# A change to a kernel

A Trainium2 kernel in raw Bass. Each change is traced through the code before it is run; then its result is given, and at the end why.

## The inputs

The reference program's inputs, by name, type and shape:

~~~text
x: float32 [2, 1024, 256]
cond_1024: float32 [2, 256]
L0_cond_gate_w: float32 [768, 4]
L0_cond_gate_b: float32 [4]
L0_cond_time_w: float32 [256, 8]
L0_cond_time_b: float32 [8]
L0_cond_ew1: float32 [4, 256, 1024]
L0_cond_eb1: float32 [4, 1024]
L0_cond_ew2: float32 [4, 1024, 256]
L0_cond_eb2: float32 [4, 256]
L0_cond_sw1: float32 [256, 1024]
L0_cond_sb1: float32 [1024]
L0_cond_sw2: float32 [1024, 256]
L0_cond_sb2: float32 [256]
L1_cond_W_z: float32 [256, 256]
L1_cond_U_z: float32 [256, 256]
L1_cond_C_z: float32 [256, 256]
L1_cond_b_z: float32 [256]
L1_cond_W_r: float32 [256, 256]
L1_cond_U_r: float32 [256, 256]
L1_cond_C_r: float32 [256, 256]
L1_cond_b_r: float32 [256]
L1_cond_W: float32 [256, 256]
L1_cond_U: float32 [256, 256]
L1_cond_C: float32 [256, 256]
L1_cond_b: float32 [256]
~~~

## The kernel

This version passes the check below. Parts that the changes do not touch are left out, as marked.

~~~python
from contextlib import ExitStack
import numpy as np
import concourse.bass as bass
from concourse import mybir
ALU = mybir.AluOpType
ACT = mybir.ActivationFunctionType
AX = mybir.AxisListType
F32 = mybir.dt.float32
F16 = mybir.dt.float16
BF16 = mybir.dt.bfloat16
I32 = mybir.dt.int32
P = 128
GATES = 3
R, Z, C = range(GATES)
GAIN = 2.0 ** 12
# ... lines 16 to 23 stand in the diff
H_FILL = 20
# ... lines 25 to 30 stand in the diff
    B, T, D = x.shape
    E, _, H = ew1.shape
    BR = E + 1
    KC = D // P
    CT = TOKENS
    CH = T // CT
    COLS = CT * B
    REGION = KC * COLS
    HT = H // P
# ... lines 40 to 42 left out
    XT = T // P
    THIRD = T // 3
    assert KC == 2 and B == 2 and D == 2 * P and 2 * REGION == RANK and E == 4
# ... lines 46 to 49 left out
    MASKED = {1: (THIRD, 2 * THIRD), 2: (0, THIRD)}
    def token_ranges(c, e):
        lo, hi = MASKED.get(e, (0, 0))
        cuts = sorted({0, CT, *(min(max(v - c * CT, 0), CT) for v in (lo, hi))})
        return [(a, b, not lo <= c * CT + a < hi) for a, b in zip(cuts, cuts[1:])]
    FIRST_BRANCHES = [e for e in (0, 1, 3, 4, 2) if any(on for *_, on in token_ranges(0, e))]
    TILES = [[(e, j) for e in (FIRST_BRANCHES if c == 0 else range(BR)) for j in range(HT)] for c in range(CH)]
    TILE0 = [sum(map(len, TILES[:c])) for c in range(CH + 1)]
    SCALED = {}
    for c in range(CH):
        n_scaled = 0 if c < 2 else SCALED[TILE0[c] - 1]
        for i, (e, j) in enumerate(TILES[c]):
            n_scaled += e < E
            SCALED[TILE0[c] + i] = n_scaled
# ... lines 64 to 70 stand in the diff
            units += [(UP, i, 0), *([(IDLE, i, 0)] if i < LAG else []), (UP, i, 1)]
        if i == LAG:
            units += [(BIAS, 0, 0), (BIAS, 0, 1)]
        if i >= LAG:
            units += [(DOWN, i - LAG, 0), (DOWN, i - LAG, 1)]
    for t in range(CT):
        for w in range(2):
            while units and len(SIDE[t, w]) < places(t, w):
# ... lines 79 to 97 left out
    ROW_B1, ROW_BG, ROW_COND = 0, BR * HT, BR * HT + GATES * KC
    ROWS = ROW_COND + B * KC
    ctx = ExitStack()
    with ctx:
# ... lines 102 to 105 left out
        def sem(name):
            return ctx.enter_context(nc.semaphore(name))
        x_rows = sb("x_rows", [P, XT, B, D])
        feat = sb("feat", [P, KC, T * B])
        expert_w = sb("expert_w", [P, BR, B])
        nothing = sb("nothing", [P, B])
        branch_rows = sb("branch_rows", [P, T * B])
        branch_w = sb("branch_w", [BR, B])
        mask_rows = sb("mask_rows", [BR, T])
        bias2_rows = sb("bias2_rows", [P, D])
        up_w = sb("up_w", [P, BR, KC, H])
        down_w = sb("down_w", [P, BR, HT, D])
        hidden = sb("hidden", [P, TILES_HELD, COLS])
        small_rows = sb("small_rows", [P, P])
        small_cols = sb("small_cols", [P, ROWS])
        wx = sb("wx", [P, GATES, KC, D])
        uf = sb("uf", [P, GATES, KC, D])
# ... lines 123 to 125 left out
        gate_bias = sb("gate_bias", [P, GATES, KC, B])
        out_feat = sb("out_feat", [P, 2, KC, SC])
        out_rows = sb("out_rows", [SC, 2, D])
        ident = sb("ident", [P, P])
        ident16 = sb("ident16", [P, P], BF16)
        ones = sb("ones", [P, P])
        gate_w_sb = sb("gate_w_sb", [P, 3, KC, E])
        time_w_sb = sb("time_w_sb", [P, KC, 2 * E])
        bias_row = sb("bias_row", [1, 3 * E])
        umax = sb("umax", [P, 1])
# ... lines 136 to 142 left out
        agg = sb("agg", [P, 3, KC, B])
        cond_tanh = sb("cond_tanh", [P, B * KC])
        cond_silu = sb("cond_silu", [P, B * KC])
# ... lines 146 to 151 left out
        before = sb("before", [B, E, E])
        rank = sb("rank", [B, E])
        picked = sb("picked", [B, BR])
        spread = sb("spread", [B, BR, B])
        keep_warm = sb("keep_warm", [P, RANK], BF16)
# ... lines 157 to 168 left out
        gate_ps = [pb("r_ps"), pb("z_ps"), pb("c_ps")]
        rc_tanh_ps = pb("rc_tanh_ps")
        z_tanh_ps = pb("z_tanh_ps")
        up_ps = [pb("up0_ps"), pb("up1_ps")]
        y_ps = pb("y_ps")
# ... lines 174 to 179 left out
        gain = lambda g: 2.0 * GAIN if g == C else GAIN
        gate_v = [g[:, :].rearrange("p (r m t b) -> p r m t b", r=2, m=KC, b=B) for g in gate_ps]
        x_in = [sem(f"x_in{i}") for i in range(XT // 2)]
        small_in = sem("small_in")
        gate_in = sem("gate_in")
        u_in_sem = sem("u_in_sem")
        wx_in = sem("wx_in")
        cond_mats_in = sem("cond_mats_in")
        up_in = [sem(f"up_in{e}") for e in range(BR)]
        down_in = [sem(f"down_in{e}") for e in range(BR)]
        warm_made = sem("warm_made")
        ident_made = sem("ident_made")
        pool_chain = sem("pool_chain")
        x_turned = sem("x_turned")
        x_copied = sem("x_copied")
        rows_turned = sem("rows_turned")
        cols_copied = sem("cols_copied")
        setup_chain = sem("setup_chain")
        umax_local = sem("umax_local")
# ... lines 199 to 202 left out
        wx_scaled = sem("wx_scaled")
        gbias_summed = sem("gbias_summed")
        gbias_made = sem("gbias_made")
        silu_tanh = sem("silu_tanh")
        silu_made = sem("silu_made")
        agg_made = sem("agg_made")
        logits_made = sem("logits_made")
        logits_shifted = sem("logits_shifted")
        exp_made = sem("exp_made")
        spread_made = sem("spread_made")
        weights_shared = sem("weights_shared")
        expert_w_made = sem("expert_w_made")
        rows_made = sem("rows_made")
        banks_marked = sem("banks_marked")
        rows_cleared = sem("rows_cleared")
        up_done = sem("up_done")
        gelu_done = sem("gelu_done")
# ... lines 220 to 225 stand in the diff
        z_summed = sem("z_summed")
        act_done = sem("act_done")
        part_ready = sem("part_ready")
        blended = sem("blended")
        body_added = sem("body_added")
# ... lines 231 to 236 left out
        block = ctx.enter_context(nc.Block())
        def scale_tile(engine, c, n, e, done):
            some = token_ranges(c, e)
            for a, b, on in some:
                cols = hidden[:, n % TILES_HELD, a * B:b * B].rearrange("p (t b) -> p t b", b=B)
# ... lines 242 to 250 stand in the diff
                                 ).then_inc(x_in[i], 16)
            def load_mats(to, some, done):
                for g in range(GATES):
                    sp.dma_start(to[:, g, :, :], some[g].rearrange("(k p) n -> p k n", p=P)).then_inc(done, 16)
            def load_up(e):
                w1 = ew1[e, :, :] if e < E else sw1
                sp.dma_start(up_w[:, e, :, :], w1.rearrange("(k p) n -> p k n", p=P)).then_inc(up_in[e], 16)
            def load_down(e):
# ... lines 259 to 273 stand in the diff
                    load_up(e)
                    load_down(e)
            for n in range(CH * BODIES):
                sp.wait_ge(turned_copied, n + 1)
                for b in range(B):
                    sp.dma_start(out[b, n * STEPS:(n + 1) * STEPS, :], out_rows[b:SC:B, n % 2, :]
                                 ).then_inc(out_written[n % 2], 16)
            for i in range(2):
                sp.wait_ge(out_written[i], CH * BODIES // 2 * B * 16)
        @block.gpsimd
        def _(pool):
            pool.memset(ones[:, :], 1.0).then_inc(ident_made, 1)
            pool.memset(ident[:, :], 0.0).then_inc(pool_chain, 1)
            pool.wait_ge(pool_chain, 1)
            pool.affine_select(out=ident[:, :], in_=ident[:, :], compare_op=ALU.not_equal, fill=1.0,
                               base=0, pattern=[[-1, P]], channel_multiplier=1).then_inc(ident_made, 1)
            pool.wait_ge(ident_made, 2)
            pool.tensor_copy(ident16[:, :], ident[:, :]).then_inc(ident_made, 1)
            pool.memset(bias2_rows[:, :], 0.0).then_inc(rows_cleared, 1)
            pool.memset(branch_rows[:, :], 0.0).then_inc(rows_cleared, 1)
            pool.wait_ge(umax_local, 1)
# ... lines 295 to 297 left out
            for c in range(1, CH):
                for i, (e, _) in enumerate(TILES[c]):
                    n = TILE0[c] + i
                    if e < E:
                        pool.wait_ge(gelu_done, n + 1)
                        scale_tile(pool, c, n, e, scaled)
        @block.scalar
        def _(act):
            act.dma_start(small_rows[ROW_B1:ROW_B1 + E * HT, :],
                          eb1.rearrange("e (t p) -> (e t) p", p=P)).then_inc(small_in, 16)
            act.dma_start(small_rows[ROW_B1 + E * HT:ROW_B1 + BR * HT, :],
                          sb1.rearrange("(t p) -> t p", p=P)).then_inc(small_in, 16)
            for g in range(GATES):
                act.dma_start(small_rows[ROW_BG + g * KC:ROW_BG + (g + 1) * KC, :],
# ... lines 312 to 336 stand in the diff
                if n >= TILES_HELD:
# ... lines 338 to 344 stand in the diff
                if g == Z:
                    act.wait_ge(z_summed, s + 1)
                    before_tanh = z_sum[:, :].rearrange("p (m b) -> p m b", b=B)
                else:
                    act.wait_ge(preact, s * GATES + g + 1)
                    before_tanh = gate_v[g][:, c % 2, :, t, :]
                act.activation((tanh_r, tanh_z, c_now)[g].rearrange("p (m b) -> p m b", b=B), before_tanh,
                               ACT.Tanh, scale=0.5 / GAIN).then_inc(act_done, 1)
            def copy_rows(n):
                act.wait_ge(turned, n + 1)
# ... lines 355 to 370 stand in the diff
                gate_tanh(s, Z)
                gate_tanh(s, C)
                if c < CH - 1:
                    for i in GELU_STEP.get(t, ()):
# ... lines 375 to 380 left out
        def _(dve):
            chain = [0]
            def link(ins):
                chain[0] += 1
                ins.then_inc(setup_chain, 1)
                dve.wait_ge(setup_chain, chain[0])
            dve.memset(keep_warm[:, :], 1.0).then_inc(warm_made, 1)
# ... lines 388 to 392 left out
            dve.memset(h_cur[:, :, :], 0.0).then_inc(part_ready, PARTS_STEP)
            dve.memset(blend[:, :], 0.0)
            link(dve.memset(picked[:, :], 1.0))
            dve.memset(half_h[:, :], 0.0).then_inc(blended, BLEND_STEP)
# ... lines 397 to 412 stand in the diff
                    feat[:, :, lo * B:hi * B].rearrange("p k (t b) -> p k b t", b=B), AX.X, ALU.add)
            link(last)
            flat = agg[:, :, :, :].rearrange("p s k b -> p s (k b)")
            dve.tensor_tensor(seg_part[:, :, 0], seg_part[:, :, 0], seg_part[:, :, 1], ALU.add)
            dve.tensor_tensor(seg_part[:, :, 2], seg_part[:, :, 2], seg_part[:, :, 3], ALU.add)
            link(dve.tensor_reduce(seg_part[:, :, 7], seg_part[:, :, 4:7], AX.X, ALU.add))
            dve.tensor_tensor(flat[:, 1, :], seg_part[:, :, 0], seg_part[:, :, 7], ALU.add)
            link(dve.tensor_tensor(flat[:, 2, :], seg_part[:, :, 2], seg_part[:, :, 7], ALU.add))
            link(dve.tensor_tensor(flat[:, 0, :], flat[:, 1, :], seg_part[:, :, 2], ALU.add))
            dve.tensor_scalar(flat[:, 0, :], flat[:, 0, :], 1.0 / T, None, ALU.mult)
            dve.tensor_scalar(flat[:, 1:3, :], flat[:, 1:3, :], 1.0 / (T - THIRD), None,
                              ALU.mult).then_inc(agg_made, 1)
            dve.wait_ge(logits_made, 1)
            link(dve.tensor_copy(modul[:, :], y_ps[0:B, 64:64 + 2 * E]))
            link(dve.tensor_scalar(modul[:, 0:E], modul[:, 0:E], 1.0, None, ALU.add))
            link(dve.tensor_tensor(logit[:, :], y_ps[0:B, 64 + 2 * E:64 + 3 * E], modul[:, 0:E], ALU.mult))
            link(dve.tensor_tensor(logit[:, :], logit[:, :], modul[:, E:2 * E], ALU.add))
# ... lines 430 to 435 stand in the diff
            link(dve.tensor_scalar(score[:, :], score[:, :], small[:, 2:3], None, ALU.mult))
            s_j = score[:, :].unsqueeze(1).broadcast_to([B, E, E])
            s_e = score[:, :].unsqueeze(2).broadcast_to([B, E, E])
            dve.tensor_tensor(above[:, :, :], s_j, s_e, ALU.is_gt)
            link(dve.tensor_tensor(equal[:, :, :], s_j, s_e, ALU.is_equal))
            link(dve.tensor_tensor(equal[:, :, :], equal[:, :, :], before[:, :, :], ALU.mult))
            link(dve.tensor_tensor(above[:, :, :], above[:, :, :], equal[:, :, :], ALU.add))
            link(dve.tensor_reduce(rank[:, :], above[:, :, :], AX.X, ALU.add))
            link(dve.scalar_tensor_tensor(picked[:, 0:E], rank[:, :], 1.5, score[:, :], ALU.is_lt, ALU.mult))
            link(dve.tensor_reduce(small[:, 3:4], picked[:, 0:E], AX.X, ALU.add))
            link(dve.tensor_scalar(small[:, 3:4], small[:, 3:4], 1e-8, None, ALU.add))
            link(dve.reciprocal(small[:, 4:5], small[:, 3:4]))
            link(dve.tensor_scalar(picked[:, 0:E], picked[:, 0:E], small[:, 4:5], None, ALU.mult))
# ... lines 449 to 454 stand in the diff
                            ).then_inc(expert_w_made, 1)
            dve.wait_ge(expert_w_made, 1)
            dve.wait_ge(gate_in, 16 * 7)
            def make_rows(lo, hi):
                return dve.tensor_tensor(
                    branch_rows[0:BR, lo * B:hi * B].rearrange("e (t b) -> e t b", b=B),
                    mask_rows[:, lo:hi].unsqueeze(2).broadcast_to([BR, hi - lo, B]),
                    branch_w[:, :].unsqueeze(1).broadcast_to([BR, hi - lo, B]), ALU.mult)
            dve.wait_ge(rows_cleared, 2)
            make_rows(0, CT).then_inc(rows_made, 1)
            def scale_first(lo, hi):
                for i in range(lo, hi):
                    e, _ = TILES[0][i]
                    if e < E:
# ... lines 469 to 486 stand in the diff
            link(dve.reciprocal(w_scale[:, :], w_scale[:, :]))
            link(dve.tensor_scalar(w_scale[:, :], w_scale[:, :], 2.0 ** 14, GAIN * 2.0 ** -6, ALU.mult, ALU.min))
            link(dve.tensor_scalar(w_scale[:, :], w_scale[:, :], GAIN * 2.0 ** -14, None, ALU.max))
            link(dve.reciprocal(half_s[:, 0:1], w_scale[:, :]))
            link(dve.tensor_scalar(half_s[:, 0:1], half_s[:, 0:1], 0.5 * GAIN, None, ALU.mult))
            dve.tensor_copy(half_s[:, 1:ST], half_s[:, 0:1].broadcast_to([P, ST - 1]))
            dve.tensor_scalar(h_unscale[:, :], w_scale[:, :], 1.0 / GAIN, None, ALU.mult)
            def seed(c, g, m):
                dve.tensor_copy(gate_v[g][:, c % 2, m, :, :],
                                gate_bias[:, g, m, :].unsqueeze(1).broadcast_to([P, CT, B])).then_inc(seeded, 1)
            def mats(w, g):
                return w[:, g, :, :].rearrange("p k n -> p (k n)")
# ... lines 499 to 526 stand in the diff
                if c == CH - 1:
                    return
                if (t, window) in SEEDS:
                    seed(c + 1, *SEEDS[t, window])
                if t == RESIDUAL_STEP:
                    residual(c + 1, window)
# ... lines 533 to 541 left out
            for s in range(T):
                c, t = divmod(s, CT)
                parts = s * PARTS_STEP
                dve.wait_ge(act_done, s * GATES + R + 1)
# ... lines 546 to 548 left out
                dve.wait_ge(preact, s * GATES + Z + 1)
                here = gate_v[Z][:, c % 2, :, :, :]
                if t == 0:
                    dve.tensor_copy(sq(z_sum[:, :]), here[:, :, 0, :]).then_inc(z_summed, 1)
                else:
                    dve.tensor_reduce(sq(z_sum[:, :]), here[:, :, t - 1:t + 1, :].rearrange("p m t b -> p m b t"),
                                      AX.X, ALU.add).then_inc(z_summed, 1)
                dve.wait_ge(part_ready, parts + PARTS_STEP + P_HIGH)
                if extras(s) == 0:
                    dve.wait_ge(act_done, s * GATES + R + 1)
# ... lines 559 to 562 left out
                dve.memset(here[:, :, t, :], 0.0).then_inc(part_ready, 1)
                dve.wait_ge(act_done, s * GATES + Z + 1)
# ... lines 565 to 570 left out
                dve.wait_ge(act_done, s * GATES + C + 1)
# ... lines 572 to 577 left out
                dve.tensor_scalar(half_h[:, :], h_now, -0.5, None, ALU.mult).then_inc(blended, 1)
# ... lines 579 to 581 left out
                last = dve.scalar_tensor_tensor(
                    out_feat[:, body % 2, :, row * B:(row + 1) * B], sq(h_now), h_unscale[:, :],
                    feat[:, :, s * B:(s + 1) * B], ALU.mult, ALU.add)
                if row == STEPS - 1:
                    last.then_inc(body_added, 1)
                if t < CT - 1:
                    side(c, t + 1, 0)
        @block.tensor
        def _(pe):
            mm = pe.matmul
            def idle(columns, bank=0, start=False):
                mm(up_ps[bank][:, IDLE_AT:IDLE_AT + columns], ident16[:, :], keep_warm[:, 0:columns],
                   start=start, stop=True, skip_group_check=True)
# ... lines 595 to 603 stand in the diff
                    pe.wait_ge(x_copied, i - 1)
                for k in range(KC):
                    for b in range(B):
                        at = (k * B + b) * P
# ... lines 608 to 626 stand in the diff
                    at = (g * KC + m) * B
                    for k in range(KC):
# ... lines 629 to 634 stand in the diff
                n = TILE0[c] + i
# ... lines 636 to 644 stand in the diff
                    last.then_inc(up_done, 1)
            def down(c, i, m):
                e, j = TILES[c][i]
                n = TILE0[c] + i
                if m == 0:
                    if c <= 1 and j == 0:
                        pe.wait_ge(down_in[e], 16)
                    if e == E:
                        pe.wait_ge(gelu_done, n + 1)
                    elif c == 0:
# ... lines 655 to 727 stand in the diff
            LOW_PRODUCTS = [(m, k, u_high) for m in range(KC) for k in range(KC)]
            def load(g, product):
                m, k, w = product
                pe.ldweights(w[:, g, k, m * P:(m + 1) * P])
# ... lines 732 to 737 left out
            def recur(s, g, low, product, last_of_sum=False, loaded=False):
                m, k, w = product
                c, t = divmod(s, CT)
                at = (c % 2) * REGION + m * COLS + t * B
                width = B if last_of_sum else min(FILL if g == C else H_FILL, RANK - at)
                if g == C:
# ... lines 744 to 753 left out
            def recur_two(s, product, last_of_sum):
                m, k, w = product
                c, t = divmod(s, CT)
                at = (c % 2) * REGION + m * COLS + (t - 1) * B
                width = 2 * B if last_of_sum else min(H_FILL, RANK - at)
                return mm(gate_ps[Z][:, at:at + width], w[:, Z, k, m * P:(m + 1) * P],
                          h_two[:, 0:width // B, k * B:(k + 1) * B], start=False, stop=last_of_sum,
                          skip_group_check=True)
            def side(c, t, window):
                for what, *of in SIDE[t, window]:
                    if what == TURN:
                        n = c * BODIES + t // STEPS
                        if n > 0:
                            pe.wait_ge(blended, (c * CT + t + 1) * BLEND_STEP + 2)
                            if n > 1:
                                pe.wait_ge(turned_copied, n - 1)
                            turn_body(n - 1)
                    elif what == IDLE:
                        if c < CH - 1:
                            idle(IDLE_FILL[window], (TILE0[c + 1] + of[0]) % 2)
                    elif c < CH - 1:
                        i, k = of[0], of[1]
                        if what == UP:
                            up(c + 1, i, k)
                        elif what == DOWN:
                            down(c + 1, i, k)
                        elif what == BIAS:
                            output_bias(c + 1, k)
                        else:
                            g, m, k = of
                            if m == 0 and k == 0:
                                pe.wait_ge(feat_ready, (c + 2) * KC)
                                pe.wait_ge(seeded, (c + 2) * GATES * KC)
                            if g == Z and k == 0:
                                pe.wait_ge(part_ready, (c * CT + t + 1) * PARTS_STEP + Z_CLEAR)
                            project(c + 1, g, m, k)
                real = 0 if c == CH - 1 else sum(what != TURN for what, *_ in SIDE[t, window])
                turning = (t, window) in TURNS
                if real == 0 or c == CH - 1:
                    for _ in range(1 + window - turning):
                        idle(IDLE_FILL[window])
# ... lines 795 to 800 stand in the diff
                for product in HIGH_PRODUCTS[1:]:
                    recur(s, R, False, product)
                load(R, LOW_PRODUCTS[0])
                pe.wait_ge(part_ready, parts + H_LOW)
                recur(s, R, True, LOW_PRODUCTS[0], loaded=True)
                for product in LOW_PRODUCTS[1:]:
                    last = recur(s, R, True, product, product is LOW_PRODUCTS[-1])
                last.then_inc(preact, 1)
                for product in MID_PRODUCTS:
                    recur(s, Z, False, product)
                if t == 0:
                    for product in LOW_PRODUCTS:
                        recur(s, Z, False, product)
                    for product in LOW_PRODUCTS:
                        last = recur(s, Z, True, product, product is LOW_PRODUCTS[-1])
                else:
                    pe.wait_ge(part_ready, parts + H_HIGH16)
                    for product in LOW_PRODUCTS:
                        last = recur_two(s, product, product is LOW_PRODUCTS[-1])
                last.then_inc(preact, 1)
# ... lines 821 to 831 left out
                for product in LOW_PRODUCTS[1:]:
                    last = recur(s, C, True, product, product is LOW_PRODUCTS[-1])
                last.then_inc(preact, 1)
# ... lines 835 to 858 left out
~~~

## The check

Each version is built for the chip and then run in the instruction-level simulator with its race detector on. The run must end, and the outputs must be finite and agree with the reference within bounds. A version can fail by a data race, a semaphore race, a deadlock, NaN or inf, wrong values, a read of memory that it has not written, or a refusal by the build. The simulator fills memory that was never written with NaN and refuses most reads of bytes that still belong to an earlier tile. The race detector takes semaphore waits and drains, with what follows from them, as order. Queue order serves between TensorE's matmuls and transposes, except in the row-tile case below; on another engine it does not order a compute instruction's write after an earlier compute instruction's read, whatever the distance. It also counts as data races, when nothing orders them, two engines on one PSUM bank and 32-partition quadrant, reads included; two matmuls from different row tiles of one tiling mode into one bank and quadrant; and two Pool instructions in which different Q7 cores both read or both write the same 16 partitions, the cores being counted from each operand's start partition. A wait on an engine's compute instruction covers its earlier compute instructions. Most reads of SBUF or PSUM bytes last written under another tensor's name are refused, padding included.

## Change 1, to the kernel above

~~~diff
--- before.py
+++ after.py
@@ -16,8 +16,8 @@
 FP16_MAX = 65504.0
 TOKENS = 64
 STEPS = 16
-TILES_HELD = 12
-FIRST_LAG = 10
+TILES_HELD = 24
+FRONT_BANKS_TO = 24
 LAG = 3
 RANK = 512
 FILL = 40
@@ -25,6 +25,7 @@
 IDLE_FILL = (256, 384)
 IDLE_SHORT = 96
 IDLE_AT = 128
+WARM_FRONT = 8
 LEAD_PADS = 11
 def moe_gru_kernel(nc, x, cond, gate_w, gate_b, time_w, time_b, ew1, eb1, ew2, eb2, sw1, sb1, sw2, sb2,
                    w_z, u_z, c_z, b_z, w_r, u_r, c_r, b_r, w_h, u_h, c_h, b_h, branch_mask, out):
@@ -64,7 +65,7 @@
     UP, DOWN, BIAS, TURN, PROJECT, IDLE = "up", "down", "bias", "turn", "project", "idle"
     SIDE = {(t, w): [] for t in range(CT) for w in range(2)}
     TURNS = [(t, 1) for t in range(1, CT, STEPS)]
-    places = lambda t, w: 1 + w - ((t, w) in TURNS)
+    places = lambda t, w: 0 if (t, w) == (0, 0) else 1 + w - ((t, w) in TURNS)
     units = []
     for i in range(BR * HT + LAG):
         if i < BR * HT:
@@ -220,6 +221,7 @@
         scaled_first = sem("scaled_first")
         scaled = sem("scaled")
         down_done = sem("down_done")
+        first_sum_done = sem("first_sum_done")
         feat_ready = sem("feat_ready")
         seeded = sem("seeded")
         preact = sem("preact")
@@ -242,9 +244,17 @@
                 w = (expert_w[:, e, :] if on else nothing[:, :]).unsqueeze(1).broadcast_to([P, b - a, B])
                 ins = engine.tensor_tensor(cols, cols, w, ALU.mult)
             ins.then_inc(done, 1)
+        EXP_BEHIND = 15
+        FRONT_BANKS = [*up_ps, gate_ps[Z], gate_ps[C]]
+        def up_bank(n):
+            return FRONT_BANKS[n % 4] if n < FRONT_BANKS_TO else up_ps[n % 2]
+        def gelus_before_up(n):
+            return max([i + 1 for i in range(max(n - 4, 0), n) if up_bank(i) is up_bank(n)], default=0)
+        def y_cols(c, m):
+            return z_tanh_ps[:, 0:COLS] if c == 0 and m == 1 else y_ps[:, m * COLS:(m + 1) * COLS]
         @block.sync
         def _(sp):
-            for i in range(XT // 2):
+            def load_x(i):
                 for b in range(B):
                     sp.dma_start(x_rows[:, 2 * i:2 * i + 2, b, :],
                                  x[b, 2 * i * P:(2 * i + 2) * P, :].rearrange("(c p) d -> p c d", p=P)
@@ -259,15 +269,27 @@
                 w2 = ew2[e, :, :] if e < E else sw2
                 sp.dma_start(down_w[:, e, :, :], w2.rearrange("(j p) n -> p j n", p=P)).then_inc(down_in[e], 16)
             first = FIRST_BRANCHES
+            load_x(0)
             load_up(first[0])
+            for i in range(1, XT // 2):
+                load_x(i)
             load_up(first[1])
+            sp.dma_start(gate_w_sb[:, :, :, :], gate_w.rearrange("(s k p) n -> p s k n", p=P, k=KC)).then_inc(gate_in, 16)
+            sp.dma_start(time_w_sb[:, :, :], time_w.rearrange("(k p) n -> p k n", p=P)).then_inc(gate_in, 16)
+            sp.dma_start(bias_row[:, 0:2 * E], time_b.rearrange("(a n) -> a n", a=1)).then_inc(gate_in, 16)
+            sp.dma_start(bias_row[:, 2 * E:3 * E], gate_b.rearrange("(a n) -> a n", a=1)).then_inc(gate_in, 16)
             load_mats(cf, c_in, cond_mats_in)
             load_mats(uf, u_in, u_in_sem)
+            sp.dma_start(mask_rows[:, :], branch_mask).then_inc(gate_in, 16)
+            sp.wait_ge(rows_cleared, 1)
+            sp.dma_start(bias2_rows[0:E, :], eb2).then_inc(gate_in, 16)
+            sp.dma_start(bias2_rows[E:BR, :], sb2.rearrange("(a n) -> a n", a=1)).then_inc(gate_in, 16)
+            load_up(first[2])
             load_down(first[0])
-            for a, b in zip(first[2:], first[1:]):
-                load_up(a)
-                load_down(b)
-            load_down(first[-1])
+            load_down(first[1])
+            load_up(first[3])
+            load_down(first[2])
+            load_down(first[3])
             load_mats(wx, w_in, wx_in)
             for e in range(BR):
                 if e not in first:
@@ -312,25 +334,13 @@
                               b_in[g].rearrange("(k p) -> k p", p=P)).then_inc(small_in, 16)
             act.dma_start(small_rows[ROW_COND:ROW_COND + B * KC, :],
                           cond.rearrange("b (k p) -> (b k) p", p=P)).then_inc(small_in, 16)
-            act.dma_start(gate_w_sb[:, :, :, :], gate_w.rearrange("(s k p) n -> p s k n", p=P, k=KC)).then_inc(gate_in, 16)
-            act.dma_start(time_w_sb[:, :, :], time_w.rearrange("(k p) n -> p k n", p=P)).then_inc(gate_in, 16)
-            act.dma_start(bias_row[:, 0:2 * E], time_b.rearrange("(a n) -> a n", a=1)).then_inc(gate_in, 16)
-            act.dma_start(bias_row[:, 2 * E:3 * E], gate_b.rearrange("(a n) -> a n", a=1)).then_inc(gate_in, 16)
-            act.dma_start(mask_rows[:, :], branch_mask).then_inc(gate_in, 16)
-            act.wait_ge(rows_cleared, 1)
-            act.dma_start(bias2_rows[0:E, :], eb2).then_inc(gate_in, 16)
-            act.dma_start(bias2_rows[E:BR, :], sb2.rearrange("(a n) -> a n", a=1)).then_inc(gate_in, 16)
             act.wait_ge(ident_made, 1)
             act.activation(table_probe[:, :], ones[:, 0:1], ACT.Gelu_apprx_tanh)
-            for i in range(XT):
+            def copy_x(i):
                 act.wait_ge(x_turned, i + 1)
                 act.activation(feat[:, :, i * P * B:(i + 1) * P * B].rearrange("p k (t b) -> p k b t", b=B),
                                turn_ps[i % 2][:, :].rearrange("p (k b t) -> p k b t", k=KC, b=B),
                                ACT.Copy).then_inc(x_copied, 1)
-                if i == 3:
-                    act.wait_ge(cols_copied, 1)
-                    act.activation(cond_tanh[:, :], small_cols[:, ROW_COND:ROW_COND + B * KC], ACT.Tanh,
-                                   scale=0.5).then_inc(silu_tanh, 1)
             def gelu(c, i):
                 e, j = TILES[c][i]
                 n = TILE0[c] + i
@@ -338,7 +348,7 @@
                     act.wait_ge(down_done, n - TILES_HELD + 1)
                 act.wait_ge(up_done, n + 1)
                 at = ROW_B1 + e * HT + j
-                act.activation(hidden[:, n % TILES_HELD, :], up_ps[n % 2][:, 0:COLS], ACT.Gelu_apprx_tanh,
+                act.activation(hidden[:, n % TILES_HELD, :], up_bank(n)[:, 0:COLS], ACT.Gelu_apprx_tanh,
                                bias=small_cols[:, at:at + 1]).then_inc(gelu_done, 1)
             def gate_tanh(s, g):
                 c, t = divmod(s, CT)
@@ -355,16 +365,23 @@
                 if n >= 2:
                     act.wait_ge(out_written[n % 2], n // 2 * B * 16)
                 act.activation(out_rows[:, n % 2, :], rows_ps, ACT.Copy).then_inc(turned_copied, 1)
+            copy_x(0)
+            copy_x(1)
+            act.wait_ge(cols_copied, 1)
+            act.activation(cond_tanh[:, :], small_cols[:, ROW_COND:ROW_COND + B * KC], ACT.Tanh,
+                           scale=0.5).then_inc(silu_tanh, 1)
+            COPIES_BEHIND = {1: (2, 3), 2: (4, 5), 3: (6, 7)}
             for i in range(len(TILES[0])):
                 gelu(0, i)
-                if i == 6:
+                for tile in COPIES_BEHIND.get(i, ()):
+                    copy_x(tile)
+                if i == EXP_BEHIND:
                     act.wait_ge(logits_shifted, 1)
                     act.activation(score[:, :], logit[:, :], ACT.Exp).then_inc(exp_made, 1)
-                if i in (24, 26, 28):
-                    g = (i - 24) // 2
-                    act.wait_ge(wx_in, 16 * GATES)
-                    w = wx[:, g, :, :].rearrange("p k n -> p (k n)")
-                    act.activation(w, w, ACT.Copy, scale=gain(g)).then_inc(wx_scaled, 1)
+            act.wait_ge(wx_in, 16 * GATES)
+            for g in range(GATES):
+                w = wx[:, g, :, :].rearrange("p k n -> p (k n)")
+                act.activation(w, w, ACT.Copy, scale=gain(g)).then_inc(wx_scaled, 1)
             for s in range(T):
                 c, t = divmod(s, CT)
                 gate_tanh(s, R)
@@ -397,16 +414,14 @@
             for e in range(1, E):
                 last = dve.memset(before[:, e, 0:e], 1.0)
             link(last)
+            dve.wait_ge(rows_turned, 1)
+            dve.tensor_copy(small_cols[:, :], y_ps[:, 0:ROWS]).then_inc(cols_copied, 1)
+            dve.wait_ge(silu_tanh, 1)
+            link(dve.scalar_tensor_tensor(cond_silu[:, :], cond_tanh[:, :], 1.0,
+                                          small_cols[:, ROW_COND:ROW_COND + B * KC], ALU.add, ALU.mult))
+            dve.tensor_scalar(cond_silu[:, :], cond_silu[:, :], 0.5, None, ALU.mult).then_inc(silu_made, 1)
             for q, (lo, hi) in enumerate(((0, 2 * P), (2 * P, THIRD), (THIRD, 4 * P), (4 * P, 2 * THIRD),
                                           (2 * THIRD, 6 * P), (6 * P, 7 * P), (7 * P, T))):
-                if q == 2:
-                    dve.wait_ge(rows_turned, 1)
-                    dve.tensor_copy(small_cols[:, :], y_ps[:, 0:ROWS]).then_inc(cols_copied, 1)
-                if q == 3:
-                    dve.wait_ge(silu_tanh, 1)
-                    link(dve.scalar_tensor_tensor(cond_silu[:, :], cond_tanh[:, :], 1.0,
-                                                  small_cols[:, ROW_COND:ROW_COND + B * KC], ALU.add, ALU.mult))
-                    dve.tensor_scalar(cond_silu[:, :], cond_silu[:, :], 0.5, None, ALU.mult).then_inc(silu_made, 1)
                 dve.wait_ge(x_copied, -(-hi // P))
                 last = dve.tensor_reduce(
                     seg_part[:, :, q].rearrange("p (k b) -> p k b", b=B),
@@ -430,6 +445,10 @@
             link(dve.tensor_reduce(small[:, 0:1], logit[:, :], AX.X, ALU.max))
             dve.tensor_scalar(logit[:, :], logit[:, :], small[:, 0:1], None, ALU.subtract
                               ).then_inc(logits_shifted, 1)
+            dve.wait_ge(u_in_sem, 16 * GATES)
+            link(dve.tensor_reduce(umax[:, :], uf[:, :, :, :].rearrange("p g k n -> p (g k n)"), AX.X,
+                                   ALU.max, apply_absolute_value=True))
+            dve.tensor_scalar(umax[:, :], umax[:, :], 2.0 ** -100, None, ALU.max).then_inc(umax_local, 1)
             dve.wait_ge(exp_made, 1)
             link(dve.tensor_reduce(small[:, 1:2], score[:, :], AX.X, ALU.add))
             link(dve.reciprocal(small[:, 2:3], small[:, 1:2]))
@@ -449,6 +468,13 @@
             dve.tensor_tensor(spread[:, :, :], picked[:, :].unsqueeze(2).broadcast_to([B, BR, B]),
                               ident[0:B, 0:B].unsqueeze(1).broadcast_to([B, BR, B]), ALU.mult
                               ).then_inc(spread_made, 1)
+            dve.wait_ge(gbias_summed, 1)
+            gb = gate_ps[0][:, 0:GATES * KC * B].rearrange("p (g k b) -> p (g k) b", k=KC, b=B)
+            bg = small_cols[:, ROW_BG:ROW_BG + GATES * KC].unsqueeze(2).broadcast_to([P, GATES * KC, B])
+            link(dve.tensor_tensor(gate_bias[:, :, :, :].rearrange("p g k b -> p (g k) b"), gb, bg, ALU.add))
+            dve.tensor_scalar(gate_bias[:, 0:C, :, :], gate_bias[:, 0:C, :, :], gain(R), None, ALU.mult)
+            dve.tensor_scalar(gate_bias[:, C, :, :], gate_bias[:, C, :, :], gain(C), None, ALU.mult
+                              ).then_inc(gbias_made, 1)
             dve.wait_ge(weights_shared, 1)
             dve.tensor_copy(branch_w[:, :], y_ps[0:BR, 16:16 + B])
             dve.tensor_copy(expert_w[:, :, :].rearrange("p e b -> p (e b)"), y_ps[:, 0:BR * B]
@@ -469,18 +495,6 @@
                         dve.wait_ge(gelu_done, i + 1)
                         scale_tile(dve, 0, i, e, scaled_first)
             scale_first(0, 6)
-            dve.wait_ge(u_in_sem, 16 * GATES)
-            link(dve.tensor_reduce(umax[:, :], uf[:, :, :, :].rearrange("p g k n -> p (g k n)"), AX.X,
-                                   ALU.max, apply_absolute_value=True))
-            dve.tensor_scalar(umax[:, :], umax[:, :], 2.0 ** -100, None, ALU.max).then_inc(umax_local, 1)
-            dve.wait_ge(gbias_summed, 1)
-            gb = gate_ps[0][:, 0:GATES * KC * B].rearrange("p (g k b) -> p (g k) b", k=KC, b=B)
-            bg = small_cols[:, ROW_BG:ROW_BG + GATES * KC].unsqueeze(2).broadcast_to([P, GATES * KC, B])
-            link(dve.tensor_tensor(gate_bias[:, :, :, :].rearrange("p g k b -> p (g k) b"), gb, bg, ALU.add))
-            dve.tensor_scalar(gate_bias[:, 0:C, :, :], gate_bias[:, 0:C, :, :], gain(R), None, ALU.mult)
-            dve.tensor_scalar(gate_bias[:, C, :, :], gate_bias[:, C, :, :], gain(C), None, ALU.mult
-                              ).then_inc(gbias_made, 1)
-            scale_first(6, 10)
             dve.wait_ge(umax_shared, 1)
             link(dve.tensor_scalar(w_scale[:, :].bitcast(I32), uall[:, :].bitcast(I32), 0x7F800000, None,
                                    ALU.bitwise_and))
@@ -499,28 +513,29 @@
             for g in range(GATES):
                 dve.tensor_scalar(mats(uf, g), mats(uf, g), w_scale[:, :], FP16_MAX, ALU.mult, ALU.min
                                   ).then_inc(u_chain, 1)
-                scale_first(10 + 4 * g, 11 + 4 * g)
+                scale_first(6 + 4 * g, 7 + 4 * g)
                 dve.wait_ge(u_chain, 2 * g + 1)
                 dve.tensor_scalar(mats(u_high, g), mats(uf, g), -FP16_MAX, None, ALU.max).then_inc(u_chain, 1)
-                scale_first(11 + 4 * g, 12 + 4 * g)
+                scale_first(7 + 4 * g, 8 + 4 * g)
                 dve.wait_ge(u_chain, 2 * g + 2)
                 dve.scalar_tensor_tensor(mats(u_mid, g), mats(uf, g), -FP16_MAX, mats(u_high, g), ALU.max,
                                          ALU.subtract).then_inc(u_split, 1)
-                scale_first(12 + 4 * g, 14 + 4 * g)
+                scale_first(8 + 4 * g, 10 + 4 * g)
+            scale_first(18, len(TILES[0]))
             dve.wait_ge(gbias_made, 1)
             dve.wait_ge(banks_marked, 1)
             for g in range(GATES):
                 for m in range(KC):
                     seed(0, g, m)
-                    scale_first(22 + g * KC + m, 23 + g * KC + m)
             dve.memset(cand, 0.0)
-            scale_first(28, len(TILES[0]))
             make_rows(CT, T).then_inc(rows_made, 1)
             def residual(c, k):
-                if k == 0:
+                if k == 0 and c == 0:
+                    dve.wait_ge(first_sum_done, 1)
+                if k == 0 and c > 0 or k == 1 and c == 0:
                     dve.wait_ge(down_done, TILE0[c + 1])
                 here = feat[:, k, c * COLS:(c + 1) * COLS]
-                dve.tensor_tensor(here, y_ps[:, k * COLS:(k + 1) * COLS], here, ALU.add).then_inc(feat_ready, 1)
+                dve.tensor_tensor(here, y_cols(c, k), here, ALU.add).then_inc(feat_ready, 1)
             for k in range(KC):
                 residual(0, k)
             def side(c, t, window):
@@ -595,9 +610,10 @@
             def idle_beside_y(columns):
                 mm(y_ps[:, KC * COLS:KC * COLS + columns], ident16[:, :], keep_warm[:, 0:columns],
                    start=False, stop=True, skip_group_check=True)
-            pe.wait_ge(ident_made, 3)
-            pe.wait_ge(warm_made, 1)
-            for i in range(XT):
+            def idle_front(columns, start=False):
+                mm(gate_ps[R][:, IDLE_AT:IDLE_AT + columns], keep_warm[:, 0:P], keep_warm[:, 0:columns],
+                   start=start, stop=True, skip_group_check=True)
+            def turn_x(i):
                 if i % 2 == 0:
                     pe.wait_ge(x_in[i // 2], B * 16)
                 if i >= 2:
@@ -608,19 +624,23 @@
                         last = pe.transpose(turn_ps[i % 2][:, at:at + P], x_rows[:, i, b, k * P:(k + 1) * P],
                                             ident[:, :])
                 last.then_inc(x_turned, 1)
-                for _ in range(2):
-                    idle(IDLE_FILL[1], start=True)
-                if i == 1:
-                    pe.wait_ge(small_in, 16 * (2 + GATES + 1))
-                    pe.transpose(y_ps[:, 0:ROWS], small_rows[0:ROWS, :], ident[0:ROWS, 0:ROWS]).then_inc(rows_turned, 1)
-            pe.wait_ge(gate_in, 16 * 7)
-            pe.wait_ge(silu_made, 1)
-            silu_v = cond_silu[:, :].rearrange("p (b k) -> p k b", k=KC)
-            for k in range(KC):
-                mm(y_ps[0:B, 64:64 + 2 * E], silu_v[:, k, :], time_w_sb[:, k, :], start=(k == 0), stop=False,
+            def time_row():
+                pe.wait_ge(gate_in, 16 * 7)
+                pe.wait_ge(silu_made, 1)
+                silu_v = cond_silu[:, :].rearrange("p (b k) -> p k b", k=KC)
+                for k in range(KC):
+                    mm(y_ps[0:B, 64:64 + 2 * E], silu_v[:, k, :], time_w_sb[:, k, :], start=(k == 0), stop=False,
+                       skip_group_check=True)
+                mm(y_ps[0:B, 64:64 + 2 * E], ones[0:1, 0:B], bias_row[:, 0:2 * E], start=False, stop=True,
                    skip_group_check=True)
-            mm(y_ps[0:B, 64:64 + 2 * E], ones[0:1, 0:B], bias_row[:, 0:2 * E], start=False, stop=True,
-               skip_group_check=True)
+            def logit_row():
+                pe.wait_ge(agg_made, 1)
+                for q in range(3):
+                    for k in range(KC):
+                        mm(y_ps[0:B, 64 + 2 * E:64 + 3 * E], agg[:, q, k, :], gate_w_sb[:, q, k, :], start=False,
+                           stop=False, skip_group_check=True)
+                mm(y_ps[0:B, 64 + 2 * E:64 + 3 * E], ones[0:1, 0:B], bias_row[:, 2 * E:3 * E], start=False,
+                   stop=True, skip_group_check=True).then_inc(logits_made, 1)
             cond_v = small_cols[:, ROW_COND:ROW_COND + B * KC].rearrange("p (b k) -> p k b", k=KC)
             def cond_part(g):
                 for m in range(KC):
@@ -629,6 +649,7 @@
                         last = mm(gate_ps[0][:, at:at + B], cf[:, g, k, m * P:(m + 1) * P], cond_v[:, k, :],
                                   start=(g == 0 and m == 0 and k == 0), stop=(k == KC - 1),
                                   skip_group_check=True)
+                    idle_front(IDLE_FILL[0])
                 return last
             def up(c, i, k):
                 e, j = TILES[c][i]
@@ -636,9 +657,9 @@
                 if k == 0:
                     if c <= 1 and j == 0:
                         pe.wait_ge(up_in[e], 16)
-                    if n >= 2:
-                        pe.wait_ge(gelu_done, n - 1)
-                last = mm(up_ps[n % 2][:, 0:COLS], up_w[:, e, k, j * P:(j + 1) * P],
+                    if gelus_before_up(n):
+                        pe.wait_ge(gelu_done, gelus_before_up(n))
+                last = mm(up_bank(n)[:, 0:COLS], up_w[:, e, k, j * P:(j + 1) * P],
                           feat[:, k, c * COLS:(c + 1) * COLS], start=(k == 0), stop=(k == KC - 1),
                           skip_group_check=True)
                 if k == KC - 1:
@@ -655,73 +676,100 @@
                         pe.wait_ge(scaled_first, SCALED[n])
                     else:
                         pe.wait_ge(scaled, SCALED[n])
-                last = mm(y_ps[:, m * COLS:(m + 1) * COLS], down_w[:, e, j, m * P:(m + 1) * P],
+                last = mm(y_cols(c, m), down_w[:, e, j, m * P:(m + 1) * P],
                           hidden[:, n % TILES_HELD, :], start=False, stop=(m == KC - 1), skip_group_check=True)
                 if m == KC - 1:
                     last.then_inc(down_done, 1)
+                return last
             def output_bias(c, m):
                 if m == 0:
                     if c > 0:
                         pe.wait_ge(feat_ready, c * KC)
                     if c <= 1:
                         pe.wait_ge(rows_made, c + 1)
-                mm(y_ps[:, m * COLS:(m + 1) * COLS], bias2_rows[:, m * P:(m + 1) * P],
-                   branch_rows[:, c * COLS:(c + 1) * COLS], start=(m == 0), stop=False, skip_group_check=True)
+                mm(y_cols(c, m), bias2_rows[:, m * P:(m + 1) * P],
+                   branch_rows[:, c * COLS:(c + 1) * COLS], start=(m == 0 or c == 0), stop=False,
+                   skip_group_check=True)
             def project(c, g, m, k):
                 at = (c % 2) * REGION + m * COLS
-                mm(gate_ps[g][:, at:at + COLS], wx[:, g, k, m * P:(m + 1) * P], feat[:, k, c * COLS:(c + 1) * COLS],
-                   start=False, stop=False, skip_group_check=True)
+                return mm(gate_ps[g][:, at:at + COLS], wx[:, g, k, m * P:(m + 1) * P],
+                          feat[:, k, c * COLS:(c + 1) * COLS], start=False, stop=False, skip_group_check=True)
             def turn_body(n):
                 pe.wait_ge(body_added, n + 1)
                 for k in range(KC):
                     last = pe.transpose(rows_ps[:, k * P:(k + 1) * P], out_feat[:, n % 2, k, :], ident[:, :])
                 last.then_inc(turned, 1)
-            first_tiles = len(TILES[0])
-            for i in range(first_tiles + FIRST_LAG):
-                if i < first_tiles:
+            def ups(lo, hi):
+                for i in range(lo, hi):
                     for k in range(KC):
                         up(0, i, k)
-                if i == 4:
-                    pe.wait_ge(agg_made, 1)
-                    for q in range(3):
-                        for k in range(KC):
-                            mm(y_ps[0:B, 64 + 2 * E:64 + 3 * E], agg[:, q, k, :], gate_w_sb[:, q, k, :], start=False,
-                               stop=False, skip_group_check=True)
-                    mm(y_ps[0:B, 64 + 2 * E:64 + 3 * E], ones[0:1, 0:B], bias_row[:, 2 * E:3 * E], start=False,
-                       stop=True, skip_group_check=True).then_inc(logits_made, 1)
-                if i == 8:
-                    pe.wait_ge(cond_mats_in, 16 * GATES)
-                    cond_part(R)
-                    cond_part(Z)
-                    cond_part(C).then_inc(gbias_summed, 1)
-                if i == FIRST_LAG:
-                    pe.wait_ge(spread_made, 1)
-                    mm(y_ps[:, 0:BR * B], ones[0:B, :], spread[:, :, :].rearrange("q e b -> q (e b)"),
-                       start=True, stop=True, skip_group_check=True)
-                    mm(y_ps[0:BR, 16:16 + B], picked[:, :], ident[0:B, 0:B], start=False, stop=True,
-                       skip_group_check=True).then_inc(weights_shared, 1)
-                if i == FIRST_LAG + 1:
-                    for m in range(KC):
-                        output_bias(0, m)
-                if i > FIRST_LAG:
-                    for m in range(KC):
-                        down(0, i - FIRST_LAG - 1, m)
-                if i == FIRST_LAG + 8:
+            pe.wait_ge(warm_made, 1)
+            for i in range(WARM_FRONT):
+                idle_front(IDLE_FILL[1], start=(i == 0))
+            pe.wait_ge(ident_made, 3)
+            turn_x(0)
+            turn_x(1)
+            pe.wait_ge(small_in, 16 * (2 + GATES + 1))
+            pe.transpose(y_ps[:, 0:ROWS], small_rows[0:ROWS, :], ident[0:ROWS, 0:ROWS]).then_inc(rows_turned, 1)
+            for _ in range(2):
+                idle_front(IDLE_FILL[1])
+            pe.wait_ge(x_copied, 1)
+            ups(0, 4)
+            turn_x(2)
+            turn_x(3)
+            ups(4, 5)
+            turn_x(4)
+            turn_x(5)
+            ups(5, 6)
+            turn_x(6)
+            turn_x(7)
+            ups(6, 8)
+            for _ in range(4):
+                idle_front(IDLE_FILL[1])
+            ups(8, 14)
+            time_row()
+            logit_row()
+            ups(14, 16)
+            pe.wait_ge(cond_mats_in, 16 * GATES)
+            cond_part(R)
+            cond_part(Z)
+            cond_part(C).then_inc(gbias_summed, 1)
+            ups(16, 20)
+            pe.wait_ge(spread_made, 1)
+            mm(y_ps[:, 0:BR * B], ones[0:B, :], spread[:, :, :].rearrange("q e b -> q (e b)"),
+               start=True, stop=True, skip_group_check=True)
+            mm(y_ps[0:BR, 16:16 + B], picked[:, :], ident[0:B, 0:B], start=False, stop=True,
+               skip_group_check=True).then_inc(weights_shared, 1)
+            ups(20, 24)
+            for m in range(KC):
+                output_bias(0, m)
+            first_tiles = len(TILES[0])
+            late = first_tiles - HT
+            for i in range(late):
+                if HT <= i < 2 * HT:
+                    ups(late + i - HT, late + i - HT + 1)
+                for m in range(KC):
+                    down(0, i, m)
+                if i == 2 * HT - 1:
                     pe.wait_ge(gbias_made, 1)
-                    pe.wait_ge(warm_made, 1)
                     for g in range(GATES):
                         last = mm(gate_ps[g][:, :], keep_warm[:, 0:P], keep_warm[:, :], start=True, stop=True,
                                   skip_group_check=True)
                     last.then_inc(banks_marked, 1)
             for m in range(KC):
-                down(0, first_tiles - 1, m)
+                for i in range(late, first_tiles):
+                    last = down(0, i, m)
+                if m == 0:
+                    last.then_inc(first_sum_done, 1)
             pe.wait_ge(wx_scaled, GATES)
             pe.wait_ge(seeded, GATES * KC)
             for k in range(KC):
                 pe.wait_ge(feat_ready, k + 1)
                 for g in range(GATES):
                     for m in range(KC):
-                        project(0, g, m, k)
+                        last = project(0, g, m, k)
+                    if k == KC - 1:
+                        last.then_inc(preact, 1)
             pe.wait_ge(u_split, GATES)
             HIGH_PRODUCTS = [(m, k, w) for m in range(KC) for k in range(KC) for w in (u_high, u_mid)]
             MID_PRODUCTS = [(m, k, u_mid) for m in range(KC) for k in range(KC)]
@@ -795,6 +843,10 @@
             for s in range(T):
                 c, t = divmod(s, CT)
                 parts = s * PARTS_STEP
+                if s == 0:
+                    side(c, t, 0)
+                    side(c, t, 1)
+                    continue
                 load(R, HIGH_PRODUCTS[0])
                 pe.wait_ge(part_ready, parts + H_HIGH)
                 recur(s, R, False, HIGH_PRODUCTS[0], loaded=True)
~~~

### Trace

1. Hunks in diff order.
- Constants: `TILES_HELD` 12→24 (slots of `hidden`), `FRONT_BANKS_TO = 24`, `WARM_FRONT = 8`; `FIRST_LAG` goes.
- `places`: no side work at (0, 0).
- New semaphore `first_sum_done`.
- Helpers: `up_bank` (up0, up1, Z and C banks for n < 24), `gelus_before_up`, `y_cols` (chunk 0, m = 1 goes to `z_tanh_ps`).
- SP: load order changes; the `gate_in` and bias2 DMAs move here from ACT.
- ACT: `copy_x` interleaved with gelus; Exp behind tile 15; wx scaling after all first gelus.
- DVE: silu, umax and gate_bias blocks move earlier; `scale_first` ranges change; `residual` waits change.
- PE: `idle_front` on `gate_ps[R]`, new front order, `idle_front` inside `cond_part`, and two-bank chunk 0 sums.
- Step 0: the recurrence is skipped; `preact` comes from `project`.

2. Space. Going by the reduce segments, T is 1024 and XT 8. The earlier `scale_first` ranges point to HT = 8, so `first_tiles` would be 32. `hidden` grows by 12 × 128 × 4 bytes = 6 KiB per partition. The total needs omitted lines, so no sum is formed; the large visible tensors (up_w and down_w at 40 KiB each, x_rows and feat at 16 KiB each) leave ample room.

3. Do the four rotating up banks wait for the right gelu? For n = 4, the earlier tile in the same bank is 0, so the wait is `gelu_done` 1. For n = 23, it is 19, so the wait is 20. At the switch, n = 24 uses up0, last used by 20, so the wait is 21; n = 25 waits 22; n = 26 shares with 24 and waits 25; n = 31 waits 30. Every reuse is ordered by `if gelus_before_up(n):` and its wait.

4. Could the front stall? PE runs `ups(0, 4)` after `x_copied` 1, and chunk 0's 64 tokens lie in x tile 0. `turn_x(4)` needs `x_copied` 3, from `copy_x(2)` behind gelu 1, which needs `up_done` 2: already issued. `turn_x(6)` needs 5, from `copy_x(4)` behind gelu 2. `copy_x(6)` and `copy_x(7)` stand behind gelu 3, and PE has issued turns 6 and 7 before anything further waits on them. Exp stands behind gelu 15 and needs `logits_shifted`, hence `logit_row`, which precedes `ups(14, 16)`; gelu 15's up needs only `gelu_done` 12. No cycle.

5. Do the moved DMAs keep their waits? `gate_in` still receives 7 increments of 16, all from SP; `sp.wait_ge(rows_cleared, 1)` is met by Pool's first memset of `bias2_rows`, which waits on nothing from SP. This closes.

6. What of the new writer on the R bank? `idle_front` writes `gate_ps[R][:, IDLE_AT:IDLE_AT + columns]`, columns 128 to 511 at most, of the same bank as `gate_ps[0]`, since R is 0. Values do not mix: cond sums use columns 0 to 11, and the first cond matmul's `start` clears only bits. The order against DVE is a different question.

`cond_part(g)` loops over m in 0, 1. Each trip issues two matmuls, k = 0 and k = 1, assigns `last`, and then, at the indentation of the m loop, runs `idle_front(IDLE_FILL[0])`, 256 columns. The function returns `last`. For g = C the order on PE is: m0k0, m0k1, idle, m1k0, m1k1 (this is `last`), idle. The line `cond_part(C).then_inc(gbias_summed, 1)` puts the increment on m1k1, so the final idle matmul follows the increment.

7. Does DVE touch that bank after only this semaphore? It runs `dve.wait_ge(gbias_summed, 1)`, takes `gb = gate_ps[0][:, 0:GATES * KC * B]`, and reads it in `tensor_tensor(... gb, bg, ALU.add)`. The wait covers m1k1 and what precedes it, not the later idle matmul. That matmul writes all 128 partitions, hence all four quadrants of this bank.

Does another wait order them? Before this point DVE waited on `logits_made` (PE before `ups(14, 16)`), `u_in_sem` (DMA), and `exp_made`. The last comes from ACT after gelu 15, which rests on `up_done` 16, a tile issued before `cond_part(R)`. None follows the trailing idle. `weights_shared` would cover it, but DVE waits for that after the read. In the other direction PE's next wait on DVE is `spread_made`, after `ups(16, 20)` and so after the idle, and DVE increments it before the read. Nothing orders the pair either way.

The Trainium skill's PSUM page states that a TensorE write and a VectorE read on one bank and quadrant collide even at disjoint columns, and that safety goes by bank and quadrant, not by address. Columns 128 to 383 against 0 to 11 are therefore no defence. The old placement had no such trailing write.

8. Remaining places. `banks_marked` overwrites the Z and C banks at i = 15, after `ups(31, 32)` waited for `gelu_done` 30, past tile 23; the R bank is covered by `gbias_made`. gelu 24 waits `down_done` 1, which PE reaches with i = 0, before up 24 at i = 8.

Chunk 0's second sum lives in `z_tanh_ps`, so `residual(0, 0)` reading `y_ps` behind `first_sum_done` does not meet the m = 1 downs. `output_bias` with `start` in both banks is correct, as each bank holds one group. Whether `turn_ps` or other views alias these banks is in omitted lines.

At step 0 the `project` loop increments `preact` once per gate at k = 1, giving 3, which matches the three waits of s = 0. `MID_PRODUCTS` and the rest start at s = 1. The omitted lines of the C branch cannot be checked.

`time_row` writes `y_ps` after `silu_made`, which follows DVE's `small_cols` copy of that bank.

9. Weighing. The fault in steps 6 and 7 exists on every schedule as an unordered pair: PE's last `idle_front` of `cond_part(C)` against DVE's gate-bias read of `gate_ps[0]`. No deadlock or unwritten read was found ahead of it, and the values would probably stay right because the columns are disjoint. The forecast is a reported data race, a PSUM bank conflict on the R bank.

Verdict before the run: it fails with a data race (chance of passing: 8 in 100).

### Result

The version failed with a data race.

~~~text
PsumBankConflict: PSUM bank conflict (core 0): DVE READ(r_ps) and the earlier PE WRITE(r_ps) both use PSUM bank 0, partitions 0-31, and nothing orders them: the earlier instruction is PE instruction #107 and engine DVE is only synchronized with PE instructions through #106.
Prior Instruction I-33559 :  PE Matmult out=[dt.float32@r_ps_set+128:[[512, 128], [1, 256]]] in=[dt.bfloat16@keep_warm_set:[[512, 128], [1, 256]], dt.bfloat16@keep_warm_set:[[512, 128], [1, 128]]] start_tensor_calc=False stop_tensor_calc=True tile_size=(128, 128) tile_position=(0, 0) 
Current Instruction I-9676 : DVE TensorTensor wait:S[gbias_summed]>=1 out=[dt.float32@gate_bias_set:[[12, 128], [1, 12]]] in=[dt.float32@r_ps_set:[[512, 128], [1, 12]], dt.float32@small_cols_set+40:[[50, 128], [1, 6], [0, 2]]] op=AluOpType.add  update:S[setup_chain]++1
~~~

## Trying a fix

Steps 6 and 7 found this fault. The message's write to r_ps at +128, 256 columns, is the last `idle_front(IDLE_FILL[0])` of `cond_part(C)`, PE instruction #107; `gbias_summed` covers PE only through #106, the m = 1, k = 1 product. The DVE add reads r_ps columns 0 to 11.

~~~diff
--- before.py
+++ after.py
@@ -645,4 +645,5 @@
             def cond_part(g):
                 for m in range(KC):
+                    idle_front(IDLE_FILL[0])
                     at = (g * KC + m) * B
                     for k in range(KC):
@@ -650,5 +651,4 @@
                                   start=(g == 0 and m == 0 and k == 0), stop=(k == KC - 1),
                                   skip_group_check=True)
-                    idle_front(IDLE_FILL[0])
                 return last
             def up(c, i, k):
~~~

Each idle matmul now precedes its pair of products, so the increment of `gbias_summed` sits on the last PE write to the R bank before the DVE read. The next one waits for `gbias_made`. The count of matmuls and the space stay the same, and the first product's `start` clears bits, not data. The remaining risk is a hidden second fault at step 0 or in left-out lines, such as the bank behind `turn_ps`; a pass is likely. Chance of passing: 80 in 100.

The patched version passed the check.

The run confirms that the reported pair is ordered and that the check finds no second fault; the patched version was not run on a chip. The patch cures the fault: all six idle matmuls stay and now come before the increment of `gbias_summed`. It adds no wait and gives up only the filler between C's last product and `ups(16, 20)`. An increment of `gbias_summed` on the last idle matmul would order the pair too; that was not run.

## Why change 1 failed

Deciding rule, from the check and the Trainium skill's PSUM page: a TensorE write and a VectorE read of one bank and quadrant must be ordered, disjoint columns or not. Before the change no write followed `last` in `cond_part`, so the increment stood on the last PE write before the read.

A chip is exposed too: the page gives `PSUM_COLLISION` and mostly wrong data for the reader. Whether the two would overlap in time was not run.

The trace in hindsight. Steps 6 and 7 decided it: the increment on the m = 1, k = 1 matmul, the idle behind it, and the search for another wait.

The weighing in step 9, "the values would probably stay right because the columns are disjoint", does not carry over to a chip. By the Trainium skill's PSUM page, colliding reads at disjoint columns mostly return wrong data.

These counts hold on recount: waits 21, 22, 25 and 30 in step 3, 3 and 5 in step 4, seven `gate_in` DMAs, three `preact` increments. Step 2 infers T, XT and HT from partial lines; step 8 leaves aliasing and the C branch to omitted lines. The pass of the patched version settles the space, the aliasing and the C branch for the check.

To carry over. When filler matmuls are added to a function that returns its last real matmul for a semaphore increment, check whether one is issued after that matmul into a bank and quadrant that the waiting engine then accesses, with no other wait to order the two; disjoint columns do not protect it.
